# A change to a kernel

A Trainium2 kernel in raw Bass. Each change is traced through the code before it is run; then its result is given, and at the end why.

## The inputs

From the reference program:

~~~python
kernel_name = 'mk_conv_preact_d2_conv_nchw64_r2_238195'
~~~

The reference program's inputs, by name, type and shape:

~~~text
x: float32 [4, 32, 128, 128]
L0_conv_W_in: float32 [255, 32]
L0_conv_W_dw: float32 [85, 1, 3, 3]
L0_conv_fft_weight: float32 [85, 1, 1, 8, 5]
L0_conv_W_out: float32 [32, 85]
L1_conv_W_in: float32 [255, 32]
L1_conv_W_dw: float32 [85, 1, 3, 3]
L1_conv_fft_weight: float32 [85, 1, 1, 8, 5]
L1_conv_W_out: float32 [32, 85]
~~~

## The kernel

This version passes the check below. Parts that the changes do not touch are left out, as marked.

~~~python
from contextlib import ExitStack
import numpy as np
import concourse.bass as bass
import concourse.mybir as mybir
F32 = mybir.dt.float32
F16 = mybir.dt.float16
I32 = mybir.dt.int32
ALU = mybir.AluOpType
ACT = mybir.ActivationFunctionType
AX = mybir.AxisListType
RMAX = bass.bass_isa.ReduceOp.max
LAYERS = 2
B, C, H, W = 4, 32, 128, 128
HID = 85
P = 8
TH, TW = 8, 16
PIX = TH * TW
STRIPS = H // TH
TPS = W // TW
POS = STRIPS * TPS
SC = TH * (W + 2)
SW = TH * W
GC = B * HID
XS = 16.0
WS = 32.0
BS = 256.0
SS = XS * WS
UNROLL = 2 * TPS
EPS = 1e-5
MAIN, ALT, GATE, THIRD = range(4)
STACKS = 4
HI_ORDER = (0, -1, 1)
LO_ORDER = (0, -1, 1)
PASSES = [(MAIN, -1), (MAIN, 0), (MAIN, 1), (ALT, -1), (ALT, 0), (ALT, 1), (THIRD, -1)]
NPASS = len(PASSES)
PROJECTIONS = 2 * B + 3
TAPS = 11
PLACED = PROJECTIONS + TAPS
GROUPS = [(1, slice(MAIN, GATE + 1), 0, 0, 0), (0, slice(MAIN, ALT + 1), 0, -1, 0), (2, slice(MAIN, ALT + 1), 0, 1, 0),
          (0, slice(GATE, GATE + 1), 0, 0, 0), (3, slice(MAIN, GATE + 1, 2), 1, 0, 0),
          (0, slice(THIRD, THIRD + 1), 1, -1, 0), (1, slice(THIRD, THIRD + 1), 1, -1, 1),
          (2, slice(THIRD, THIRD + 1), 1, -1, 2), (3, slice(ALT, ALT + 1), 1, 1, 0)]
LOADS = [[(b, group) for b in range(B)] for group in GROUPS]
BY_DMA = LOADS[0] + LOADS[1] + LOADS[2] + LOADS[3] + LOADS[4] + LOADS[5]
BY_COPY = LOADS[6] + LOADS[7] + LOADS[8]
FIRST_BY_ACT = LOADS[3]
FIRST_BY_COPY = LOADS[5] + BY_COPY
FIRST_BY_DMA = LOADS[0] + LOADS[1] + LOADS[2] + LOADS[4]
FIRST_BY_POOL = FIRST_BY_DMA[2::3] + FIRST_BY_DMA[-1:]
FIRST_BY_SP = [load for load in FIRST_BY_DMA if load not in FIRST_BY_POOL]
def build(nc, x_in, w_in, w_dw, w_fft, w_out, basis, eye16, eye32, fold, y_out):
    ctx = ExitStack()
    with ctx:
        def sb(name, shape, dt=F32):
            return ctx.enter_context(nc.sbuf_tensor(name, shape, dt))
        def sem(name):
            return ctx.enter_context(nc.semaphore(name))
        x = sb("x", [128, H + 2, W])
        xn = sb("xn", [128, TH + 2, W])
        parts = [sb(f"parts{i}", [128, 2, 3, SC], F16) for i in range(2)]
        stack = [sb(f"stack{i}", [128, STACKS, B, SC], F16) for i in range(2)]
        bas = sb("bas", [128, 4, 128], F16)
        id16 = sb("id16", [128, 128], F16)
        id32 = sb("id32", [128, 128])
        fold_sb = sb("fold_sb", [P * (P // 2 + 1), 128])
        win = [sb(f"win{i}", [128, 3 * HID]) for i in range(LAYERS)]
        wdw = [sb(f"wdw{i}", [128, 9 * HID]) for i in range(LAYERS)]
        fft = [sb(f"fft{i}", [P * (P // 2 + 1), HID]) for i in range(LAYERS)]
        vh = sb("vh", [128, 9, HID], F16)
        vl = sb("vl", [128, 9, HID], F16)
        wh = sb("wh", [128, 3 * HID], F16)
        wl = sb("wl", [128, 3 * HID], F16)
# ... lines 73 to 75 left out
        p2 = sb("p2", [128, 2, LAYERS])
        ip2 = sb("ip2", [128, 2, LAYERS])
        cw = [sb(f"cw{i}", [128, NPASS, HID], F16) for i in range(LAYERS)]
        gw = [sb(f"gw{i}", [128, HID], F16) for i in range(LAYERS)]
        fw = [sb(f"fw{i}", [128, 2, GC], F16) for i in range(LAYERS)]
        weff = [sb(f"weff{i}", [128, HID]) for i in range(LAYERS)]
        wo = [sb(f"wo{i}", [HID, C]) for i in range(LAYERS)]
        gsc = [sb(f"gsc{i}", [128, 1]) for i in range(LAYERS)]
# ... lines 84 to 87 left out
        power = sb("power", [128, 1])
        nr = sb("nr", [128, 4])
        rstd = sb("rstd", [128, 1])
        xt = sb("xt", [128, 2, 256], F16)
        fh = sb("fh", [128, 2, 128], F16)
        fl = sb("fl", [128, 2, 128], F16)
        g = sb("g", [128, 2, GC])
        y32 = sb("y32", [128, 2, GC])
        yh = sb("yh", [128, 2, GC], F16)
# ... lines 97 to 99 left out
        def bank(name):
            return ctx.enter_context(nc.psum_tensor(name, [128, 512], F32))
        ps_s = [bank("ps_s0"), bank("ps_s1")]
        ps_g, ps_xt, ps_x, ps_z, ps_ft, ps_o = (bank(n) for n in ("ps_g", "ps_xt", "ps_x", "ps_z", "ps_ft", "ps_o"))
        s_const = sem("s_const")
        s_basis = sem("s_basis")
        s_w = [sem(f"s_w{i}") for i in range(LAYERS)]
        s_wo = sem("s_wo")
        s_x = [sem(f"s_x{i}") for i in range(STRIPS)]
        s_zero = sem("s_zero")
        s_idle = sem("s_idle")
        s_amax = sem("s_amax")
        s_all = sem("s_all")
        s_fold = sem("s_fold")
        s_chain = sem("s_chain")
        s_ready = sem("s_ready")
        s_scaled = sem("s_scaled")
        s_merged = sem("s_merged")
        s_wh = sem("s_wh")
        s_wl = sem("s_wl")
# ... lines 120 to 124 left out
        s_xn = sem("s_xn")
        s_xh = sem("s_xh")
        s_xl = sem("s_xl")
        s_stk = [sem(f"s_stk{i}") for i in range(2)]
        s_first = sem("s_first")
        s_acopy = sem("s_acopy")
        s_copy = sem("s_copy")
        s_xtp = sem("s_xtp")
        s_xt = sem("s_xt")
        s_fp = sem("s_fp")
        s_fh = sem("s_fh")
        s_fl = sem("s_fl")
        s_z = sem("s_z")
        s_y = sem("s_y")
        s_yh = sem("s_yh")
        s_yl = sem("s_yl")
        s_gate = sem("s_gate")
# ... lines 142 to 150 left out
        def need(eng, semaphore, value):
            if not isinstance(value, int) or value > 0:
                eng.wait_ge(semaphore, value)
        LEAD = 4
        FIRST = 4
        ITERS = (POS - LEAD - FIRST) // UNROLL
        TAIL = FIRST + ITERS * UNROLL
        def schedule(eng, step):
            for i in range(-LEAD, FIRST):
                step(i, 0, True)
            with eng.Fori(0, ITERS) as it:
                for i in range(FIRST, FIRST + UNROLL):
                    step(i, it, False)
            for i in range(TAIL, POS + 2):
                step(i, 0, True)
        def live(i, offset, edge):
            return not edge or 0 <= i + offset < POS
        def staged(i):
            if i < 0:
                return 1, i + LEAD
            s, part = (i // TPS + 1, 4) if i % TPS == 0 else (i // TPS + 2, i % TPS - 4)
            return s, part if part >= 0 and s < STRIPS else None
        def copied(i):
            thirds = (1, 3, 5)
            s, k = i // TPS + 1, i % TPS
            return s, thirds.index(k) if k in thirds and s < STRIPS and i > 0 else None
        def group_ap(s, load):
            b, (k, kinds, part, dy, dx) = load
            dst = stack[s % 2][C * k:C * k + C, kinds, b, 0:SC - TH * dx]
            src = parts[s % 2][C * b:C * b + C, part, 1 + dy, TH * dx:SC]
            return dst, src[:, None, :].broadcast_to([C, len(range(*kinds.indices(STACKS))), SC - TH * dx])
        def load_stacks(eng, l, s, loads, loaded):
            need(eng, s_s, l * POS + (s - 1) * TPS)
            waited = None
            for load in loads:
                part, dy = load[1][2:4]
                if (part, dy) != waited:
                    waited = (part, dy)
                    eng.wait_ge((s_xh, s_xl)[part], 3 * (l * STRIPS + s) + (HI_ORDER, LO_ORDER)[part].index(dy) + 1)
                dst, src = group_ap(s, load)
                eng.dma_start(dst, src).then_inc(loaded, 16)
        def store(sp, s):
            sp.wait_ge(s_res, (LAYERS - 1) * POS + (s + 1) * TPS)
            sp.dma_start(y_out[:, s * SW:(s + 1) * SW], x[:, 1 + TH * s:1 + TH * s + TH, :].rearrange("p r w -> p (r w)")).then_inc(s_out, 16)
        def load_weights(eng, l):
            for b in range(B):
                eng.dma_start(win[l][C * b:C * b + C, :], w_in[l]).then_inc(s_w[l], 16)
            eng.dma_start(wdw[l][:, :], w_dw[l].partition_broadcast(128)).then_inc(s_w[l], 16)
            eng.dma_start(fft[l][:, :], w_fft[l]).then_inc(s_w[l], 16)
        @block.sync
        def _(sp):
            for s in range(STRIPS):
                if s == 2:
                    load_weights(sp, 0)
                    sp.dma_start(fold_sb[:, :], fold).then_inc(s_basis, 16)
                if s == 4:
                    load_weights(sp, 1)
                sp.dma_start(x[:, 1 + TH * s:1 + TH * s + TH, :].rearrange("p r w -> p (r w)"), x_in[:, s * SW:(s + 1) * SW]).then_inc(s_x[s], 16)
            sp.dma_start(bas[:, :, :], basis).then_inc(s_const, 16)
            sp.dma_start(id16[:, :], eye16).then_inc(s_const, 16)
            sp.dma_start(id32[:, :], eye32).then_inc(s_const, 16)
            for l in range(LAYERS):
                sp.dma_start(wo[l][:, :], w_out[l]).then_inc(s_wo, 16)
            for l in range(LAYERS):
                for s in range(STRIPS):
# ... lines 216 to 218 left out
            for s in (STRIPS - 2, STRIPS - 1):
                store(sp, s)
            sp.wait_ge(s_out, 16 * STRIPS)
        @block.tensor
        def _(pe):
            mm = nc.tensor.matmul
            pe.wait_ge(s_basis, 16)
            for l in range(LAYERS):
                pe.wait_ge(s_w[l], 16 * (B + 2))
                mm((ps_x, ps_ft)[l][:, 0:HID], fold_sb[:, :], fft[l][:, :], start=True, stop=True).then_inc(s_fold, 1)
            pe.wait_ge(s_const, 48)
            for l in range(LAYERS):
                base = l * POS
                def step(i, it, edge, l=l, base=base):
                    n = base + i + UNROLL * it
                    sk = stack[(i // TPS) % 2]
                    s = ps_s[i % 2]
                    def pixels(kind, b, dx, rows=128):
                        col = TH * (1 + TW * (i % TPS) + dx)
                        return sk[0:rows, kind, b, col:col + PIX]
                    def conv(b):
                        for m, (kind, dx) in enumerate(PASSES):
                            rows = 3 * C if kind == THIRD else 128
                            mm(s[:, HID * b:HID * (b + 1)], pixels(kind, b, dx, rows), cw[l][0:rows, m, :],
                               start=(b == 0 and m == 0), stop=False)
                    def gate(images):
                        for b in images:
                            t = mm(ps_g[:, HID * b:HID * (b + 1)], pixels(GATE, b, 0), gw[l][:, :],
                                   start=(b == 0), stop=(b == B - 1))
                        return t
                    def stacks_loaded():
                        odd = (i // TPS) % 2
                        strips = l * (STRIPS // 2) + i // UNROLL + 1 + it
                        less = 0 if odd else (l + 1) * (len(BY_DMA) - len(FIRST_BY_SP))
                        pe.wait_ge(s_stk[odd], strips * (16 * len(BY_DMA)) - 16 * less)
                        more = (l + 1) * (len(FIRST_BY_COPY) - len(BY_COPY))
                        pe.wait_ge(s_copy, (l * STRIPS + i // TPS + 1 + 2 * it) * len(BY_COPY) + more)
                        if i == 0:
                            pe.wait_ge(s_first, (l + 1) * 16 * len(FIRST_BY_POOL))
                            pe.wait_ge(s_acopy, (l + 1) * len(FIRST_BY_ACT))
                    if live(i, 0, edge):
                        need(pe, s_f, n - 1)
                        if i % TPS == 0:
                            stacks_loaded()
                        if i == 0:
                            pe.wait_ge(s_ready, PLACED * (l + 1))
                            pe.wait_ge(s_wo, 16 * LAYERS)
                            pe.wait_ge(s_idle, 2)
                        conv(0)
                    if live(i, -2, edge):
                        k = i % 2
# ... lines 270 to 272 left out
                            t = nc.tensor.transpose(ps_ft[0:HID, b * 128:(b + 1) * 128],
                                                    f[:, k, HID * b:HID * (b + 1)], id32[:, :])
                        t.then_inc(s_ftp, 1)
                    if live(i, 4, edge):
                        if (i + 4) % TPS == 0:
                            strips = l * STRIPS + (i + 4) // TPS + 2 * it
                            pe.wait_ge(s_xh, 3 * strips + 1)
                            pe.wait_ge(s_xl, 3 * strips + 1)
                        need(pe, s_xt, n + 4)
                        col = TH * (1 + TW * ((i + 4) % TPS))
                        for part in range(2):
                            t = mm(ps_xt[:, 128 * part:128 * part + 128],
                                   parts[((i + 4) // TPS) % 2][:, part, 1, col:col + PIX], id16[:, :],
                                   start=(part == 0), stop=(part == 1))
                        t.then_inc(s_xtp, 1)
                    if live(i, 0, edge):
                        need(pe, s_gelu, n)
                        gate(range(B // 2))
                        conv(1)
                    if live(i, 3, edge):
                        k = (i + 3) % 2
                        need(pe, s_xt, n + 4)
                        need(pe, s_fh, n + 3)
                        need(pe, s_fl, n + 3)
                        mm(ps_x[:, 0:128], xt[:, k, 0:128], bas[:, 0, :], start=True, stop=False)
                        mm(ps_x[:, 0:128], xt[:, k, 0:128], bas[:, 1, :], start=False, stop=False)
                        mm(ps_x[:, 0:128], xt[:, k, 128:256], bas[:, 0, :], start=False, stop=True).then_inc(s_fp, 1)
                    if live(i, 0, edge):
                        gate(range(B // 2, B)).then_inc(s_gate, 1)
                        conv(2)
                    if live(i, 2, edge):
                        k = i % 2
                        if i == -2:
                            pe.wait_ge(s_ready, PLACED * l + PROJECTIONS)
                        need(pe, s_fh, n + 3)
                        need(pe, s_fl, n + 3)
                        need(pe, s_y, n + 2)
                        mm(ps_z[:, 0:GC], fh[:, k, :], fw[l][:, 0, :], start=True, stop=False)
                        mm(ps_z[:, 0:GC], fh[:, k, :], fw[l][:, 1, :], start=False, stop=False)
                        mm(ps_z[:, 0:GC], fl[:, k, :], fw[l][:, 0, :], start=False, stop=True).then_inc(s_z, 1)
                    if live(i, 0, edge):
                        conv(3)
                        k = i % 2
# ... lines 316 to 318 left out
                        need(pe, s_yl, n + 1)
                        mm(s[:, 0:GC], bas[:, 2, :], yl[:, k, :], start=False, stop=True).then_inc(s_s, 1)
                    if live(i, -2, edge):
                        k = i % 2
# ... lines 323 to 330 left out
        def _(act):
            def arrange(l):
                def hi_of_projection():
                    act.wait_ge(s_scaled, l + 1)
                    need(act, s_ready, PLACED * l)
                    need(act, s_wl, l)
                    nc.scalar.activation(wh[:, :], win[l][:, :], ACT.Copy).then_inc(s_wh, 1)
                def hi_of_taps():
                    act.wait_ge(s_merged, l + 1)
                    need(act, s_vl, l)
                    nc.scalar.activation(vh[:, :, :].rearrange("p t o -> p (t o)"), wdw[l][:, :], ACT.Copy).then_inc(s_vh, 1)
                def place(semaphore, count, copies):
                    act.wait_ge(s_wh, l + 1)
                    act.wait_ge(s_vh, l + 1)
                    act.wait_ge(semaphore, count)
                    for dst, src in copies:
                        nc.scalar.activation(dst, src, ACT.Copy).then_inc(s_ready, 1)
                def rows(group):
                    return slice(C * group, C * group + C)
                of_projections = [(fw[l][rows(b), part, HID * b:HID * b + HID], src[rows(b), HID:2 * HID])
                                  for part, src in enumerate((wh, wl)) for b in range(B)]
                of_projections += [(gw[l][rows(k), :], src[rows(k), 2 * HID:3 * HID])
                                   for k, src in ((0, wh), (1, wl), (3, wh))]
                of_taps = [(cw[l][rows(k), m:m + 3, :], src[rows(k), 3 * dy + 3:3 * dy + 6, :])
                           for m, sources in ((0, ((vh, -1), (vh, 0), (vh, 1), (vh, 0))),
                                              (3, ((vl, -1), (vl, 0), (vl, 1), (vh, 1))))
                           for k, (src, dy) in enumerate(sources)]
                of_taps += [(cw[l][rows(k), 6, :], vh[rows(k), k, :]) for k in range(3)]
                assert (len(of_projections), len(of_taps)) == (PROJECTIONS, TAPS)
                return [hi_of_projection, hi_of_taps,
                        lambda: place(s_wl, l + 1, of_projections[:PROJECTIONS // 2]),
                        lambda: place(s_wl, l + 1, of_projections[PROJECTIONS // 2:]),
                        lambda: place(s_vl, l + 1, of_taps[:TAPS // 3]),
                        lambda: place(s_vl, l + 1, of_taps[TAPS // 3:2 * TAPS // 3]),
                        lambda: place(s_vl, l + 1, of_taps[2 * TAPS // 3:])]
            act.wait_ge(s_zero, 6)
            for piece in arrange(0):
                piece()
            for l in range(LAYERS):
                base = l * POS
                pieces = arrange(1) if l == 0 else []
                def hi_part(s, it, dy, l=l):
                    act.wait_ge(s_xn, l * STRIPS + s + 2 * it + 1)
                    if dy == HI_ORDER[0]:
                        need(act, s_s, l * POS + (s - 2 + 2 * it) * TPS + 1 if l or s > 1 else 0)
                        need(act, s_xtp, l * POS + (s - 1 + 2 * it) * TPS)
                    nc.scalar.activation(
                        parts[s % 2][:, 0, 1 + dy, TH:TH + SW].rearrange("p (w r) -> p w r", r=TH),
                        xn[:, 1 + dy:1 + dy + TH, :].rearrange("p r w -> p w r"),
                        ACT.Copy).then_inc(s_xh, 1)
                for dy in HI_ORDER:
                    hi_part(0, 0, dy)
                def copy_group(k, l=l):
                    need(act, s_s, l * POS - TPS)
                    act.wait_ge(s_xh, 3 * l * STRIPS + 1)
                    dst, src = group_ap(0, FIRST_BY_ACT[k])
                    nc.scalar.activation(dst, src, ACT.Copy).then_inc(s_acopy, 1)
                copy_group(0)
                def step(i, it, edge, l=l, base=base, pieces=pieces):
                    n = base + i + UNROLL * it
                    if live(i, -2, edge):
                        need(act, s_ftp, n - 1)
                        need(act, s_o, n - 3)
                        nc.scalar.activation(ft[:, i % 2, :], ps_ft[0:HID, 0:B * 128], ACT.Copy).then_inc(s_ft, 1)
                    if live(i, 4, edge):
                        need(act, s_xtp, n + 5)
                        need(act, s_fp, n + 3)
                        nc.scalar.activation(xt[:, i % 2, :], ps_xt[:, 0:256], ACT.Copy).then_inc(s_xt, 1)
                    if live(i, 3, edge):
                        need(act, s_fp, n + 4)
                        need(act, s_z, n + 2)
                        nc.scalar.activation(fh[:, (i + 3) % 2, :], ps_x[:, 0:128], ACT.Copy,
                                             scale=1.0 / BS).then_inc(s_fh, 1)
                    if live(i, 0, edge):
                        need(act, s_gate, n + 1)
                        need(act, s_f, n - 1)
                        nc.scalar.activation(g[:, i % 2, :], ps_g[:, 0:GC], ACT.Gelu,
                                             scale=gsc[l][:, 0:1]).then_inc(s_gelu, 1)
                    if live(i, 2, edge):
                        need(act, s_y, n + 3)
                        need(act, s_s, n + 1)
                        nc.scalar.activation(yh[:, i % 2, :], y32[:, i % 2, :], ACT.Copy).then_inc(s_yh, 1)
                    if -LEAD < i < 0:
                        copy_group(i + LEAD)
                    s, part = staged(i)
                    if part in (1, 2, 3):
                        hi_part(s, it, HI_ORDER[part - 1])
                    if 0 < i - TAIL <= len(pieces):
                        pieces[i - TAIL - 1]()
# ... lines 420 to 435 left out
                def step(i, it, edge, base=base):
                    n = base + i + UNROLL * it
                    if live(i, 2, edge):
                        k = i % 2
                        need(pool, s_yh, n + 3)
                        need(pool, s_s, n + 1)
                        nc.gpsimd.tensor_tensor(yl[:, k, :], y32[:, k, :], yh[:, k, :],
                                                ALU.subtract).then_inc(s_yl, 1)
                schedule(pool, step)
        @block.vector
        def _(dve):
            links = [0]
            v = nc.vector
            def link(ins):
                links[0] += 1
                ins.then_inc(s_chain, 1)
                dve.wait_ge(s_chain, links[0])
            def maxima():
                for l in range(LAYERS):
                    dve.wait_ge(s_w[l], 16 * (B + 2))
                    for k, raw in enumerate((win[l], wdw[l], fft[l])):
                        rows = raw.shape[0]
                        last = v.tensor_reduce(amax[0:rows, k, l:l + 1], raw[:, :], AX.X, ALU.max,
                                               apply_absolute_value=True)
                last.then_inc(s_amax, 1)
# ... lines 461 to 470 left out
            def prepare(l):
                taps = wdw[l][:, :].rearrange("p (t o) -> p t o", t=9)
                def scale():
                    v.tensor_scalar(win[l][:, :], win[l][:, :], ip2[:, 0, l:l + 1], WS, ALU.mult,
                                    ALU.mult).then_inc(s_scaled, 1)
                def merge():
                    dve.wait_ge(s_scaled, l + 1)
                    v.scalar_tensor_tensor(taps, taps, ip2[:, 1, l:l + 1],
                                           win[l][:, None, 0:HID].broadcast_to([128, 9, HID]),
                                           ALU.mult, ALU.mult).then_inc(s_merged, 1)
                def lo_of_projection():
                    dve.wait_ge(s_wh, l + 1)
                    need(dve, s_ready, PLACED * l)
                    v.tensor_tensor(wl[:, :], win[l][:, :], wh[:, :], ALU.subtract).then_inc(s_wl, 1)
                def lo_of_taps():
                    dve.wait_ge(s_vh, l + 1)
                    v.tensor_tensor(vl[:, :, :], taps, vh[:, :, :], ALU.subtract).then_inc(s_vl, 1)
                return [scale, merge, lo_of_projection, lo_of_taps]
            def spectra():
                for l in range(LAYERS):
                    dve.wait_ge(s_fold, l + 1)
                    v.tensor_scalar(weff[l][:, :], (ps_x, ps_ft)[l][:, 0:HID], ip2[:, 1, l:l + 1], 1.0 / BS,
                                    ALU.mult, ALU.mult)
            for i in range(2):
                v.memset(parts[i][:, :, :, 0:TH], 0.0).then_inc(s_zero, 1)
                v.memset(parts[i][:, :, :, SC - TH:SC], 0.0).then_inc(s_zero, 1)
            for row in (0, H + 1):
                v.memset(x[:, row, :], 0.0)
            for l in range(LAYERS):
                v.memset(gw[l][:, :], 0.0)
                v.memset(fw[l][:, :, :], 0.0).then_inc(s_zero, 1)
            link(v.memset(amax[:, :, :], 0.0))
            def strip_stats(s, it=0):
                for h in range(2):
                    row = 1 + TH * s + TH // 2 * h + 2 * TH * it
                    last = v.bn_stats(st[:, bass.ds(2 * s + h + 4 * it, 1), :].rearrange("p a b -> p (a b)"),
                                      x[:, bass.ds(row, TH // 2), :].rearrange("p r w -> p (r w)"))
                return last
# ... lines 509 to 516 left out
            for l in range(LAYERS):
# ... lines 518 to 527 left out
                def norm(s, it, l=l):
                    need(dve, s_xl, 3 * (l * STRIPS + s - 1 + 2 * it))
                    v.tensor_scalar(xn[:, :, :], x[:, bass.ds(TH * s + 2 * TH * it, TH + 2), :], mv[:, 0:1],
                                    rstd[:, 0:1], ALU.subtract, ALU.mult).then_inc(s_xn, 1)
                def lo_part(s, it, dy, l=l):
                    dve.wait_ge(s_xh, 3 * (l * STRIPS + s + 2 * it) + HI_ORDER.index(dy) + 1)
                    part = parts[s % 2][:, :, 1 + dy, TH:TH + SW].rearrange("p a (w r) -> p a w r", r=TH)
                    v.tensor_tensor(part[:, 1], xn[:, 1 + dy:1 + dy + TH, :].rearrange("p r w -> p w r"),
                                    part[:, 0], ALU.subtract).then_inc(s_xl, 1)
                def copy_groups(s, it, loads, l=l):
                    if s == 0:
                        need(dve, s_s, l * POS - TPS)
                    dve.wait_ge(s_xh, 3 * (l * STRIPS + s + 1 + 2 * it))
                    dve.wait_ge(s_xl, 3 * (l * STRIPS + s + 1 + 2 * it))
                    for load in loads:
                        dst, src = group_ap(s, load)
                        v.tensor_copy(dst, src).then_inc(s_copy, 1)
                norm(0, 0)
                for dy in LO_ORDER:
                    lo_part(0, 0, dy)
                copy_groups(0, 0, FIRST_BY_COPY[:B])
                pieces = prepare(1) if l == 0 else []
                def step(i, it, edge, l=l, base=base, pieces=pieces):
                    n = base + i + UNROLL * it
                    if live(i, -1, edge):
                        k = (i - 1) % 2
                        need(dve, s_s, n)
                        need(dve, s_gelu, n)
                        if l + 1 < LAYERS and i % TPS == 2:
                            need(dve, s_res, n - 2)
                        need(dve, s_ftp, n - 2)
                        v.tensor_tensor(f[:, k, :], ps_s[k][:, 0:GC], g[:, k, :], ALU.mult).then_inc(s_f, 1)
                        if l + 1 < LAYERS and i % TPS == 2 and i > TPS:
                            strip_stats(i // TPS - 1, it)
                    if live(i, 3, edge):
                        k = (i + 3) % 2
                        need(dve, s_fh, n + 4)
                        need(dve, s_z, n + 2)
                        v.scalar_tensor_tensor(fl[:, k, :], ps_x[:, 0:128], 1.0 / BS, fh[:, k, :],
                                               ALU.mult, ALU.subtract).then_inc(s_fl, 1)
                    if live(i, 2, edge):
                        k = i % 2
                        need(dve, s_z, n + 3)
                        need(dve, s_yl, n + 1)
                        v.tensor_tensor(y32[:, k, :].rearrange("p (b o) -> p b o", b=B),
                                        ps_z[:, 0:GC].rearrange("p (b o) -> p b o", b=B),
                                        weff[l][:, None, :].broadcast_to([128, B, HID]),
                                        ALU.mult).then_inc(s_y, 1)
                    if live(i, -2, edge):
                        q = i - 2
                        need(dve, s_o, n - 1)
                        xv = x[:, bass.ds(1 + TH * (q // TPS) + 2 * TH * it, TH),
                               TW * (q % TPS):TW * (q % TPS) + TW].rearrange("p r w -> p w r")
                        v.scalar_tensor_tensor(xv, ps_o[:, 0:128].rearrange("p (w r) -> p w r", r=TH),
                                               osc[l][:, 0:1], xv, ALU.mult, ALU.add).then_inc(s_res, 1)
                    s, part = staged(i)
                    if part == 0:
                        norm(s, it)
                    elif part in (2, 3, 4):
                        lo_part(s, it, LO_ORDER[part - 2])
                    if -LEAD < i < 0:
                        copy_groups(0, 0, FIRST_BY_COPY[B * (i + LEAD):B * (i + LEAD + 1)])
                    s, third = copied(i)
                    if third is not None:
                        copy_groups(s, it, BY_COPY[B * third:B * (third + 1)])
                    if 0 <= i - TAIL < len(pieces):
                        pieces[i - TAIL]()
                schedule(dve, step)
                if l + 1 < LAYERS:
                    dve.wait_ge(s_res, base + POS)
                    link(strip_stats(STRIPS - 1))
def fourier():
# ... lines 600 to 618 left out
def constants():
    basis, sources = fourier()
# ... lines 621 to 625 left out
    packed = np.zeros((128, 4, 128), np.float16)
# ... lines 627 to 629 left out
    fold = np.zeros((P * (P // 2 + 1), 128), np.float32)
    for k, src in enumerate(sources):
        for kh, kw in src:
            fold[kh * (P // 2 + 1) + kw, [k, P * P + k]] += 1.0 / len(src)
    return {"basis": packed, "eye16": np.eye(128, dtype=np.float16), "eye32": np.eye(128, dtype=np.float32),
            "fold": fold}
def kernel(**inputs):
    import concourse.bacc as bacc
    from concourse.bass_utils import run_bass_kernel_spmd
    arrays = {"x": np.ascontiguousarray(np.asarray(inputs["x"]).reshape(B * C, H * W))}
    for l in range(LAYERS):
        raw = {k: np.asarray(inputs[f"L{l}_conv_{k}"]) for k in ("W_in", "W_dw", "fft_weight", "W_out")}
        arrays[f"w_in{l}"] = np.ascontiguousarray(raw["W_in"].T)
        arrays[f"w_dw{l}"] = np.ascontiguousarray(raw["W_dw"].reshape(HID, 9).T.reshape(9 * HID))
        arrays[f"w_fft{l}"] = np.ascontiguousarray(raw["fft_weight"].reshape(HID, -1).T)
        arrays[f"w_out{l}"] = np.ascontiguousarray(raw["W_out"].T)
    arrays.update(constants())
    nc = bacc.Bacc("TRN2", target_bir_lowering=False, num_devices=1)
    ap = {k: nc.dram_tensor("in_" + k, a.shape, mybir.dt.from_np(a.dtype), kind="ExternalInput").ap()
          for k, a in arrays.items()}
    y = nc.dram_tensor("out_y", (B * C, H * W), F32, kind="ExternalOutput").ap()
    per_layer = [[ap[f"{k}{l}"] for l in range(LAYERS)] for k in ("w_in", "w_dw", "w_fft", "w_out")]
    build(nc, ap["x"], *per_layer, ap["basis"], ap["eye16"], ap["eye32"], ap["fold"], y)
    got = run_bass_kernel_spmd(nc, [{"in_" + k: a for k, a in arrays.items()}], core_ids=[0])
    return got.results[0]["out_y"].reshape(B, C, H, W)
~~~

## The check

Each version is built for the chip and then run in the instruction-level simulator with its race detector on. The run must end, and the outputs must be finite and agree with the reference within bounds. A version can fail by a data race, a semaphore race, a deadlock, NaN or inf, wrong values, a read of memory that it has not written, or a refusal by the build. The simulator fills memory that was never written with NaN and refuses most reads of bytes that still belong to an earlier tile.

## Change 1, to the kernel above

~~~diff
--- before.py
+++ after.py
@@ -24,6 +24,7 @@
 XS = 16.0
 WS = 32.0
 BS = 256.0
+US = 1 / 128
 SS = XS * WS
 UNROLL = 2 * TPS
 EPS = 1e-5
@@ -33,7 +34,7 @@
 LO_ORDER = (0, -1, 1)
 PASSES = [(MAIN, -1), (MAIN, 0), (MAIN, 1), (ALT, -1), (ALT, 0), (ALT, 1), (THIRD, -1)]
 NPASS = len(PASSES)
-PROJECTIONS = 2 * B + 3
+PROJECTIONS = 3
 TAPS = 11
 PLACED = PROJECTIONS + TAPS
 GROUPS = [(1, slice(MAIN, GATE + 1), 0, 0, 0), (0, slice(MAIN, ALT + 1), 0, -1, 0), (2, slice(MAIN, ALT + 1), 0, 1, 0),
@@ -41,14 +42,17 @@
           (0, slice(THIRD, THIRD + 1), 1, -1, 0), (1, slice(THIRD, THIRD + 1), 1, -1, 1),
           (2, slice(THIRD, THIRD + 1), 1, -1, 2), (3, slice(ALT, ALT + 1), 1, 1, 0)]
 LOADS = [[(b, group) for b in range(B)] for group in GROUPS]
-BY_DMA = LOADS[0] + LOADS[1] + LOADS[2] + LOADS[3] + LOADS[4] + LOADS[5]
+PLAIN = LOADS[0] + LOADS[3] + LOADS[4]
+def parted(loads):
+    return [load for load in loads if load in PLAIN], [load for load in loads if load not in PLAIN]
+BY_DMA = PLAIN + LOADS[1] + LOADS[2] + LOADS[5]
 BY_COPY = LOADS[6] + LOADS[7] + LOADS[8]
 FIRST_BY_ACT = LOADS[3]
 FIRST_BY_COPY = LOADS[5] + BY_COPY
-FIRST_BY_DMA = LOADS[0] + LOADS[1] + LOADS[2] + LOADS[4]
+FIRST_BY_DMA = LOADS[0] + LOADS[1] + LOADS[4] + LOADS[2]
 FIRST_BY_POOL = FIRST_BY_DMA[2::3] + FIRST_BY_DMA[-1:]
 FIRST_BY_SP = [load for load in FIRST_BY_DMA if load not in FIRST_BY_POOL]
-def build(nc, x_in, w_in, w_dw, w_fft, w_out, basis, eye16, eye32, fold, y_out):
+def build(nc, x_in, w_in, w_dw, w_fft, w_out, basis, eye32, fold, y_out):
     ctx = ExitStack()
     with ctx:
         def sb(name, shape, dt=F32):
@@ -60,7 +64,6 @@
         parts = [sb(f"parts{i}", [128, 2, 3, SC], F16) for i in range(2)]
         stack = [sb(f"stack{i}", [128, STACKS, B, SC], F16) for i in range(2)]
         bas = sb("bas", [128, 4, 128], F16)
-        id16 = sb("id16", [128, 128], F16)
         id32 = sb("id32", [128, 128])
         fold_sb = sb("fold_sb", [P * (P // 2 + 1), 128])
         win = [sb(f"win{i}", [128, 3 * HID]) for i in range(LAYERS)]
@@ -76,8 +79,7 @@
         p2 = sb("p2", [128, 2, LAYERS])
         ip2 = sb("ip2", [128, 2, LAYERS])
         cw = [sb(f"cw{i}", [128, NPASS, HID], F16) for i in range(LAYERS)]
-        gw = [sb(f"gw{i}", [128, HID], F16) for i in range(LAYERS)]
-        fw = [sb(f"fw{i}", [128, 2, GC], F16) for i in range(LAYERS)]
+        pw = [sb(f"pw{i}", [128, 2, HID], F16) for i in range(LAYERS)]
         weff = [sb(f"weff{i}", [128, HID]) for i in range(LAYERS)]
         wo = [sb(f"wo{i}", [HID, C]) for i in range(LAYERS)]
         gsc = [sb(f"gsc{i}", [128, 1]) for i in range(LAYERS)]
@@ -88,9 +90,8 @@
         power = sb("power", [128, 1])
         nr = sb("nr", [128, 4])
         rstd = sb("rstd", [128, 1])
-        xt = sb("xt", [128, 2, 256], F16)
-        fh = sb("fh", [128, 2, 128], F16)
-        fl = sb("fl", [128, 2, 128], F16)
+        uh = sb("uh", [128, 2, GC], F16)
+        ul = sb("ul", [128, 2, GC], F16)
         g = sb("g", [128, 2, GC])
         y32 = sb("y32", [128, 2, GC])
         yh = sb("yh", [128, 2, GC], F16)
@@ -100,7 +101,8 @@
         def bank(name):
             return ctx.enter_context(nc.psum_tensor(name, [128, 512], F32))
         ps_s = [bank("ps_s0"), bank("ps_s1")]
-        ps_g, ps_xt, ps_x, ps_z, ps_ft, ps_o = (bank(n) for n in ("ps_g", "ps_xt", "ps_x", "ps_z", "ps_ft", "ps_o"))
+        ps_u = [bank("ps_u0"), bank("ps_u1")]
+        ps_g, ps_z, ps_ft, ps_o = (bank(n) for n in ("ps_g", "ps_z", "ps_ft", "ps_o"))
         s_const = sem("s_const")
         s_basis = sem("s_basis")
         s_w = [sem(f"s_w{i}") for i in range(LAYERS)]
@@ -111,6 +113,7 @@
         s_amax = sem("s_amax")
         s_all = sem("s_all")
         s_fold = sem("s_fold")
+        s_weff = sem("s_weff")
         s_chain = sem("s_chain")
         s_ready = sem("s_ready")
         s_scaled = sem("s_scaled")
@@ -125,15 +128,13 @@
         s_xn = sem("s_xn")
         s_xh = sem("s_xh")
         s_xl = sem("s_xl")
-        s_stk = [sem(f"s_stk{i}") for i in range(2)]
-        s_first = sem("s_first")
+        s_stk = [[sem(f"s_stk_{kind}{i}") for kind in ("gate", "conv")] for i in range(2)]
+        s_first = [sem(f"s_first_{kind}") for kind in ("gate", "conv")]
         s_acopy = sem("s_acopy")
         s_copy = sem("s_copy")
-        s_xtp = sem("s_xtp")
-        s_xt = sem("s_xt")
-        s_fp = sem("s_fp")
-        s_fh = sem("s_fh")
-        s_fl = sem("s_fl")
+        s_u = sem("s_u")
+        s_uh = sem("s_uh")
+        s_ul = sem("s_ul")
         s_z = sem("s_z")
         s_y = sem("s_y")
         s_yh = sem("s_yh")
@@ -188,7 +189,7 @@
                     waited = (part, dy)
                     eng.wait_ge((s_xh, s_xl)[part], 3 * (l * STRIPS + s) + (HI_ORDER, LO_ORDER)[part].index(dy) + 1)
                 dst, src = group_ap(s, load)
-                eng.dma_start(dst, src).then_inc(loaded, 16)
+                eng.dma_start(dst, src).then_inc(loaded[load not in PLAIN], 16)
         def store(sp, s):
             sp.wait_ge(s_res, (LAYERS - 1) * POS + (s + 1) * TPS)
             sp.dma_start(y_out[:, s * SW:(s + 1) * SW], x[:, 1 + TH * s:1 + TH * s + TH, :].rearrange("p r w -> p (r w)")).then_inc(s_out, 16)
@@ -207,7 +208,6 @@
                     load_weights(sp, 1)
                 sp.dma_start(x[:, 1 + TH * s:1 + TH * s + TH, :].rearrange("p r w -> p (r w)"), x_in[:, s * SW:(s + 1) * SW]).then_inc(s_x[s], 16)
             sp.dma_start(bas[:, :, :], basis).then_inc(s_const, 16)
-            sp.dma_start(id16[:, :], eye16).then_inc(s_const, 16)
             sp.dma_start(id32[:, :], eye32).then_inc(s_const, 16)
             for l in range(LAYERS):
                 sp.dma_start(wo[l][:, :], w_out[l]).then_inc(s_wo, 16)
@@ -225,45 +225,42 @@
             pe.wait_ge(s_basis, 16)
             for l in range(LAYERS):
                 pe.wait_ge(s_w[l], 16 * (B + 2))
-                mm((ps_x, ps_ft)[l][:, 0:HID], fold_sb[:, :], fft[l][:, :], start=True, stop=True).then_inc(s_fold, 1)
-            pe.wait_ge(s_const, 48)
+                mm(ps_u[l][:, 0:HID], fold_sb[:, :], fft[l][:, :], start=True, stop=True).then_inc(s_fold, 1)
+            pe.wait_ge(s_const, 32)
             for l in range(LAYERS):
                 base = l * POS
                 def step(i, it, edge, l=l, base=base):
                     n = base + i + UNROLL * it
-                    sk = stack[(i // TPS) % 2]
                     s = ps_s[i % 2]
-                    def pixels(kind, b, dx, rows=128):
+                    def pixels(kind, i, b, dx, rows=128):
                         col = TH * (1 + TW * (i % TPS) + dx)
-                        return sk[0:rows, kind, b, col:col + PIX]
+                        return stack[(i // TPS) % 2][0:rows, kind, b, col:col + PIX]
                     def conv(b):
                         for m, (kind, dx) in enumerate(PASSES):
                             rows = 3 * C if kind == THIRD else 128
-                            mm(s[:, HID * b:HID * (b + 1)], pixels(kind, b, dx, rows), cw[l][0:rows, m, :],
+                            mm(s[:, HID * b:HID * (b + 1)], pixels(kind, i, b, dx, rows), cw[l][0:rows, m, :],
                                start=(b == 0 and m == 0), stop=False)
-                    def gate(images):
+                    def project(bank, which, i, images):
                         for b in images:
-                            t = mm(ps_g[:, HID * b:HID * (b + 1)], pixels(GATE, b, 0), gw[l][:, :],
+                            t = mm(bank[:, HID * b:HID * (b + 1)], pixels(GATE, i, b, 0), pw[l][:, which, :],
                                    start=(b == 0), stop=(b == B - 1))
                         return t
-                    def stacks_loaded():
-                        odd = (i // TPS) % 2
-                        strips = l * (STRIPS // 2) + i // UNROLL + 1 + it
-                        less = 0 if odd else (l + 1) * (len(BY_DMA) - len(FIRST_BY_SP))
-                        pe.wait_ge(s_stk[odd], strips * (16 * len(BY_DMA)) - 16 * less)
-                        more = (l + 1) * (len(FIRST_BY_COPY) - len(BY_COPY))
-                        pe.wait_ge(s_copy, (l * STRIPS + i // TPS + 1 + 2 * it) * len(BY_COPY) + more)
-                        if i == 0:
-                            pe.wait_ge(s_first, (l + 1) * 16 * len(FIRST_BY_POOL))
-                            pe.wait_ge(s_acopy, (l + 1) * len(FIRST_BY_ACT))
+                    def stacks_loaded(s, conv):
+                        strips = l * (STRIPS // 2) + s // 2 + 1 + it
+                        usual, first = len(parted(BY_DMA)[conv]), len(parted(FIRST_BY_SP)[conv])
+                        less = 0 if s % 2 else (l + 1) * (usual - first)
+                        pe.wait_ge(s_stk[s % 2][conv], strips * (16 * usual) - 16 * less)
+                        if s == 0:
+                            pe.wait_ge(s_first[conv], (l + 1) * 16 * len(parted(FIRST_BY_POOL)[conv]))
                     if live(i, 0, edge):
                         need(pe, s_f, n - 1)
                         if i % TPS == 0:
-                            stacks_loaded()
+                            stacks_loaded(i // TPS, 1)
+                            more = (l + 1) * (len(FIRST_BY_COPY) - len(BY_COPY))
+                            pe.wait_ge(s_copy, (l * STRIPS + i // TPS + 1 + 2 * it) * len(BY_COPY) + more)
                         if i == 0:
                             pe.wait_ge(s_ready, PLACED * (l + 1))
                             pe.wait_ge(s_wo, 16 * LAYERS)
-                            pe.wait_ge(s_idle, 2)
                         conv(0)
                     if live(i, -2, edge):
                         k = i % 2
@@ -273,43 +270,32 @@
                             t = nc.tensor.transpose(ps_ft[0:HID, b * 128:(b + 1) * 128],
                                                     f[:, k, HID * b:HID * (b + 1)], id32[:, :])
                         t.then_inc(s_ftp, 1)
-                    if live(i, 4, edge):
-                        if (i + 4) % TPS == 0:
-                            strips = l * STRIPS + (i + 4) // TPS + 2 * it
-                            pe.wait_ge(s_xh, 3 * strips + 1)
-                            pe.wait_ge(s_xl, 3 * strips + 1)
-                        need(pe, s_xt, n + 4)
-                        col = TH * (1 + TW * ((i + 4) % TPS))
-                        for part in range(2):
-                            t = mm(ps_xt[:, 128 * part:128 * part + 128],
-                                   parts[((i + 4) // TPS) % 2][:, part, 1, col:col + PIX], id16[:, :],
-                                   start=(part == 0), stop=(part == 1))
-                        t.then_inc(s_xtp, 1)
                     if live(i, 0, edge):
                         need(pe, s_gelu, n)
-                        gate(range(B // 2))
+                        project(ps_g, 1, i, range(B // 2))
                         conv(1)
                     if live(i, 3, edge):
-                        k = (i + 3) % 2
-                        need(pe, s_xt, n + 4)
-                        need(pe, s_fh, n + 3)
-                        need(pe, s_fl, n + 3)
-                        mm(ps_x[:, 0:128], xt[:, k, 0:128], bas[:, 0, :], start=True, stop=False)
-                        mm(ps_x[:, 0:128], xt[:, k, 0:128], bas[:, 1, :], start=False, stop=False)
-                        mm(ps_x[:, 0:128], xt[:, k, 128:256], bas[:, 0, :], start=False, stop=True).then_inc(s_fp, 1)
+                        if (i + 3) % TPS == 0:
+                            stacks_loaded((i + 3) // TPS, 0)
+                        if i == -3:
+                            pe.wait_ge(s_acopy, (l + 1) * len(FIRST_BY_ACT))
+                            pe.wait_ge(s_idle, 2)
+                            pe.wait_ge(s_ready, PLACED * l + PROJECTIONS)
+                            pe.wait_ge(s_weff, LAYERS)
+                        need(pe, s_uh, n + 2)
+                        need(pe, s_ul, n + 2)
+                        project(ps_u[(i + 3) % 2], 0, i + 3, range(B)).then_inc(s_u, 1)
                     if live(i, 0, edge):
-                        gate(range(B // 2, B)).then_inc(s_gate, 1)
+                        project(ps_g, 1, i, range(B // 2, B)).then_inc(s_gate, 1)
                         conv(2)
                     if live(i, 2, edge):
                         k = i % 2
-                        if i == -2:
-                            pe.wait_ge(s_ready, PLACED * l + PROJECTIONS)
-                        need(pe, s_fh, n + 3)
-                        need(pe, s_fl, n + 3)
+                        need(pe, s_uh, n + 3)
                         need(pe, s_y, n + 2)
-                        mm(ps_z[:, 0:GC], fh[:, k, :], fw[l][:, 0, :], start=True, stop=False)
-                        mm(ps_z[:, 0:GC], fh[:, k, :], fw[l][:, 1, :], start=False, stop=False)
-                        mm(ps_z[:, 0:GC], fl[:, k, :], fw[l][:, 0, :], start=False, stop=True).then_inc(s_z, 1)
+                        mm(ps_z[:, 0:GC], bas[:, 0, :], uh[:, k, :], start=True, stop=False)
+                        mm(ps_z[:, 0:GC], bas[:, 1, :], uh[:, k, :], start=False, stop=False)
+                        need(pe, s_ul, n + 3)
+                        mm(ps_z[:, 0:GC], bas[:, 0, :], ul[:, k, :], start=False, stop=True).then_inc(s_z, 1)
                     if live(i, 0, edge):
                         conv(3)
                         k = i % 2
@@ -347,10 +333,8 @@
                         nc.scalar.activation(dst, src, ACT.Copy).then_inc(s_ready, 1)
                 def rows(group):
                     return slice(C * group, C * group + C)
-                of_projections = [(fw[l][rows(b), part, HID * b:HID * b + HID], src[rows(b), HID:2 * HID])
-                                  for part, src in enumerate((wh, wl)) for b in range(B)]
-                of_projections += [(gw[l][rows(k), :], src[rows(k), 2 * HID:3 * HID])
-                                   for k, src in ((0, wh), (1, wl), (3, wh))]
+                of_projections = [(pw[l][rows(k), :, :], src[rows(k), HID:3 * HID].rearrange("p (a o) -> p a o", a=2))
+                                  for k, src in ((0, wh), (1, wl), (3, wh))]
                 of_taps = [(cw[l][rows(k), m:m + 3, :], src[rows(k), 3 * dy + 3:3 * dy + 6, :])
                            for m, sources in ((0, ((vh, -1), (vh, 0), (vh, 1), (vh, 0))),
                                               (3, ((vl, -1), (vl, 0), (vl, 1), (vh, 1))))
@@ -358,8 +342,7 @@
                 of_taps += [(cw[l][rows(k), 6, :], vh[rows(k), k, :]) for k in range(3)]
                 assert (len(of_projections), len(of_taps)) == (PROJECTIONS, TAPS)
                 return [hi_of_projection, hi_of_taps,
-                        lambda: place(s_wl, l + 1, of_projections[:PROJECTIONS // 2]),
-                        lambda: place(s_wl, l + 1, of_projections[PROJECTIONS // 2:]),
+                        lambda: place(s_wl, l + 1, of_projections),
                         lambda: place(s_vl, l + 1, of_taps[:TAPS // 3]),
                         lambda: place(s_vl, l + 1, of_taps[TAPS // 3:2 * TAPS // 3]),
                         lambda: place(s_vl, l + 1, of_taps[2 * TAPS // 3:])]
@@ -373,7 +356,6 @@
                     act.wait_ge(s_xn, l * STRIPS + s + 2 * it + 1)
                     if dy == HI_ORDER[0]:
                         need(act, s_s, l * POS + (s - 2 + 2 * it) * TPS + 1 if l or s > 1 else 0)
-                        need(act, s_xtp, l * POS + (s - 1 + 2 * it) * TPS)
                     nc.scalar.activation(
                         parts[s % 2][:, 0, 1 + dy, TH:TH + SW].rearrange("p (w r) -> p w r", r=TH),
                         xn[:, 1 + dy:1 + dy + TH, :].rearrange("p r w -> p w r"),
@@ -392,15 +374,11 @@
                         need(act, s_ftp, n - 1)
                         need(act, s_o, n - 3)
                         nc.scalar.activation(ft[:, i % 2, :], ps_ft[0:HID, 0:B * 128], ACT.Copy).then_inc(s_ft, 1)
-                    if live(i, 4, edge):
-                        need(act, s_xtp, n + 5)
-                        need(act, s_fp, n + 3)
-                        nc.scalar.activation(xt[:, i % 2, :], ps_xt[:, 0:256], ACT.Copy).then_inc(s_xt, 1)
                     if live(i, 3, edge):
-                        need(act, s_fp, n + 4)
+                        k = (i + 3) % 2
+                        need(act, s_u, n + 4)
                         need(act, s_z, n + 2)
-                        nc.scalar.activation(fh[:, (i + 3) % 2, :], ps_x[:, 0:128], ACT.Copy,
-                                             scale=1.0 / BS).then_inc(s_fh, 1)
+                        nc.scalar.activation(uh[:, k, :], ps_u[k][:, 0:GC], ACT.Copy, scale=US).then_inc(s_uh, 1)
                     if live(i, 0, edge):
                         need(act, s_gate, n + 1)
                         need(act, s_f, n - 1)
@@ -489,16 +467,15 @@
             def spectra():
                 for l in range(LAYERS):
                     dve.wait_ge(s_fold, l + 1)
-                    v.tensor_scalar(weff[l][:, :], (ps_x, ps_ft)[l][:, 0:HID], ip2[:, 1, l:l + 1], 1.0 / BS,
-                                    ALU.mult, ALU.mult)
+                    v.tensor_scalar(weff[l][:, :], ps_u[l][:, 0:HID], ip2[:, 1, l:l + 1], 1.0 / (BS * BS * US),
+                                    ALU.mult, ALU.mult).then_inc(s_weff, 1)
             for i in range(2):
                 v.memset(parts[i][:, :, :, 0:TH], 0.0).then_inc(s_zero, 1)
                 v.memset(parts[i][:, :, :, SC - TH:SC], 0.0).then_inc(s_zero, 1)
             for row in (0, H + 1):
                 v.memset(x[:, row, :], 0.0)
             for l in range(LAYERS):
-                v.memset(gw[l][:, :], 0.0)
-                v.memset(fw[l][:, :, :], 0.0).then_inc(s_zero, 1)
+                v.memset(pw[l][:, :, :], 0.0).then_inc(s_zero, 1)
             link(v.memset(amax[:, :, :], 0.0))
             def strip_stats(s, it=0):
                 for h in range(2):
@@ -561,10 +538,10 @@
                             strip_stats(i // TPS - 1, it)
                     if live(i, 3, edge):
                         k = (i + 3) % 2
-                        need(dve, s_fh, n + 4)
+                        need(dve, s_uh, n + 4)
                         need(dve, s_z, n + 2)
-                        v.scalar_tensor_tensor(fl[:, k, :], ps_x[:, 0:128], 1.0 / BS, fh[:, k, :],
-                                               ALU.mult, ALU.subtract).then_inc(s_fl, 1)
+                        v.scalar_tensor_tensor(ul[:, k, :], ps_u[k][:, 0:GC], US, uh[:, k, :],
+                                               ALU.mult, ALU.subtract).then_inc(s_ul, 1)
                     if live(i, 2, edge):
                         k = i % 2
                         need(dve, s_z, n + 3)
@@ -631,7 +608,7 @@
     for k, src in enumerate(sources):
         for kh, kw in src:
             fold[kh * (P // 2 + 1) + kw, [k, P * P + k]] += 1.0 / len(src)
-    return {"basis": packed, "eye16": np.eye(128, dtype=np.float16), "eye32": np.eye(128, dtype=np.float32),
+    return {"basis": packed, "eye32": np.eye(128, dtype=np.float32),
             "fold": fold}
 def kernel(**inputs):
     import concourse.bacc as bacc
@@ -649,6 +626,6 @@
           for k, a in arrays.items()}
     y = nc.dram_tensor("out_y", (B * C, H * W), F32, kind="ExternalOutput").ap()
     per_layer = [[ap[f"{k}{l}"] for l in range(LAYERS)] for k in ("w_in", "w_dw", "w_fft", "w_out")]
-    build(nc, ap["x"], *per_layer, ap["basis"], ap["eye16"], ap["eye32"], ap["fold"], y)
+    build(nc, ap["x"], *per_layer, ap["basis"], ap["eye32"], ap["fold"], y)
     got = run_bass_kernel_spmd(nc, [{"in_" + k: a for k, a in arrays.items()}], core_ids=[0])
     return got.results[0]["out_y"].reshape(B, C, H, W)
~~~

### Trace

1. The hunks, in order.
- Constants: `US = 1 / 128` is added and `PROJECTIONS` goes from 11 to 3, so `PLACED` becomes 14.
- Loads: `PLAIN` and `parted` are new. `BY_DMA` and `FIRST_BY_DMA` are reordered.
- Buffers: `id16`, `gw`, `fw`, `xt`, `fh`, `fl` go. `pw`, `uh`, `ul` arrive.
- PSUM: `ps_xt`, `ps_x` become `ps_u[0]`, `ps_u[1]`.
- Semaphores: `s_weff`, `s_u`, `s_uh`, `s_ul` are new. `s_stk` and `s_first` are split into gate and conv. The `s_xtp`, `s_xt`, `s_fp`, `s_fh`, `s_fl` set goes.
- `load_stacks` picks its semaphore by `load not in PLAIN`. The constants wait drops from 48 to 32.
- PE: the transpose stage at `i+4` goes. A projection of position `i+3` out of the GATE stack comes in, and the waits on `s_acopy` and `s_idle` move from `i == 0` to `i == -3`. The z matmuls take `bas` as first operand.
- ACT: three placements, a `uh` evacuation, and the `s_xtp` wait removed from `hi_part`. DVE: `spectra`, the memsets and `ul`.
- Host: `eye16` is dropped.

2. PSUM space. The banks are `ps_s0`, `ps_s1`, `ps_u0`, `ps_u1`, `ps_g`, `ps_z`, `ps_ft`, `ps_o`: eight of 2 KiB, exactly the eight there are. GC = 340 fp32 = 1360 bytes fits in one. In SBUF the removed `fw` and `xt` outweigh `uh` and `ul`, roughly; growth is small.

3. Constants wait. `s_const` is now incremented by `bas` and `id32`, 2 × 16 = 32, matching `pe.wait_ge(s_const, 32)`. That closes.

4. Placement. `pw[l][rows(k), :, :]` is [32, 2, 85], and its source `src[rows(k), HID:3 * HID]` rearranged is [32, 2, 85]. Index 0 holds columns 85..169 (frequency branch) and index 1 holds 170..254 (gate). Groups 0, 1, 3 get wh, wl, wh against stack rows hi, hi, lo. Group 2 stays zero from the `pw` memset. Does the `s_zero` count still hold? Four increments from `parts` and two from `pw` make 6, equal to `act.wait_ge(s_zero, 6)`.

5. Split DMA counts for strip 0. `FIRST_BY_DMA` has 16 entries: L0 at 0..3, L1 at 4..7, L4 at 8..11, L2 at 12..15. Pool takes 2, 5, 8, 11, 14, 15, of which 2, 8, 11 are plain. SP takes 0, 1, 3, 4, 6, 7, 9, 10, 12, 13, of which 0, 1, 3, 9, 10 are plain. The gate wait is `strips * (16 * usual) - 16 * less` = 192 − 16 × 7 = 80 = 5 × 16, and `s_first[0]` is awaited at 48 = 3 × 16. Conv: usual 12, first 5, again 80, with `s_first[1]` at 48. All reachable. The callers of `load_stacks` are in left-out lines. For a middle trip, i = 13, it = 0: s = 2, strips = 2, gate wait 384 − 112 = 272 = 80 + 192, right.

6. Moved wait on `s_acopy`. Who increments it, and when? The printed increments are in `copy_group(k)`, one per call: `nc.scalar.activation(dst, src, ACT.Copy).then_inc(s_acopy, 1)`. `copy_group(0)` runs before `schedule`. The others come from the unchanged lines
`if -LEAD < i < 0:` / `copy_group(i + LEAD)`, so k = 1 at i = −3, k = 2 at i = −2, k = 3 at i = −1. They stand near the end of ACT's step, after the ft, uh, gelu and yh parts.

7. PE by hand, layer 0. Step −4: `live(-4, 3)` is −1, not live; nothing is issued there now. Step −3: `live(-3, 3)` is 0, live. `(i + 3) % TPS == 0` gives `stacks_loaded(0, 0)`. Then `i == -3` gives `pe.wait_ge(s_acopy, (l + 1) * len(FIRST_BY_ACT))`, which is `s_acopy >= 4`, since `LOADS[3]` has B = 4 entries. Only past that wait does `project(ps_u[0], 0, 0, range(B)).then_inc(s_u, 1)` issue, the first increment of `s_u`.

8. ACT by hand, layer 0. Before the schedule `s_acopy` is 1. Step −4: `live(-4, 3)` and `live(-4, 2)` fail, `-LEAD < -4` is false, and `staged(-4)` is (1, 0), so nothing is issued. Step −3: `live(-3, 3)` holds, n = −3, and `need(act, s_u, n + 4)` is `s_u >= 1`. This stands ahead of `copy_group(1)` in the same step.

9. Does the pair close into a cycle? PE needs `s_acopy >= 4` before raising `s_u` to 1. ACT needs `s_u >= 1` before `copy_group(1)`, `(2)` and `(3)` can take `s_acopy` from 1 to 4. The Trainium skill's PSUM page describes the ScalarE queue as strict FIFO, so the later copies cannot pass the blocked wait and activation.

10. Could another engine release it? DVE's copies increment `s_copy`. Its `ul` waits `s_uh >= 1`, which ACT would raise only after `s_u`. The left-out lines near Pool are not visible, but the old wait at `i == 0` asked for exactly the four that `copy_group` makes, and `FIRST_BY_ACT` is consumed by no other printed line. In the old code step −3 of ACT waited on `s_xtp` and `s_fp`, which PE fed from `parts` and `xt` with no `s_acopy` wait, so the copies at −3..−1 came in time for i = 0. Moving the consumer to −3 without moving the copies makes the loop.

11. Remaining places. WAR on `ps_u[k]`: PE at position n+3 waits `s_uh` and `s_ul` at n+2, which covers position n+1, the same bank. ACT and DVE reads of one bank are ordered by `need(dve, s_uh, n + 4)`. The removed `s_xtp` wait in `hi_part` guarded PE's reads of `parts`, which no longer exist. The stack copiers of strip s−2 are still covered by the `s_s` wait, because PE passes the stack waits first.

12. `spectra` reads `ps_u[l]` before the first projection, which is held by `pe.wait_ge(s_weff, LAYERS)`; two increments are made. The factor `1.0 / (BS * BS * US)` carries one BS for each use of the basis and undoes US, while the old form had 1/BS in `fh` and 1/BS in `weff`. This agrees; the basis layout itself lies in left-out lines. Nothing here fails earlier than the cycle.

13. Weighing. No build rule is broken by the printed operands, and no unordered pair was found before PE reaches step −3. The wait cycle between `s_acopy >= 4` on PE and `s_u >= 1` on ACT does not depend on timing: every schedule halts at step −3 of layer 0. The forecast is a deadlock.

Verdict before the run: it deadlocks (chance of passing: 3 in 100).

### Result

The version deadlocked.

~~~text
DeadlockException: Deadlock detected!
simulate(): machine quiescent with 15 timeline(s) still parked — deadlock:
  Core 0: ACT waits for PE, PE waits for ACT.
  The program has branches, so an instruction said to be still to come may never run.
  Core 0: ACT is stuck at I-5308 (Activation, kernel.py:381): s_u (Sem149) is 0 and must be >= 1. PE I-1063 (Matmult, kernel.py:245) would add 1, but c
~~~

## Trying a fix

Step 9 found it: ACT's parked `s_u` wait at 0, needing 1, stands before `copy_group(1)`, while PE wants `s_acopy >= 4` before `s_u` rises. The message is cut at PE. The repair issues all four copies before `schedule`; their inputs are ready there, and PE needs them at step −3.

~~~diff
--- before.py
+++ after.py
@@ -368,5 +368,6 @@
                     dst, src = group_ap(0, FIRST_BY_ACT[k])
                     nc.scalar.activation(dst, src, ACT.Copy).then_inc(s_acopy, 1)
-                copy_group(0)
+                for k in range(len(FIRST_BY_ACT)):
+                    copy_group(k)
                 def step(i, it, edge, l=l, base=base, pieces=pieces):
                     n = base + i + UNROLL * it
@@ -389,6 +390,4 @@
                         need(act, s_s, n + 1)
                         nc.scalar.activation(yh[:, i % 2, :], y32[:, i % 2, :], ACT.Copy).then_inc(s_yh, 1)
-                    if -LEAD < i < 0:
-                        copy_group(i + LEAD)
                     s, part = staged(i)
                     if part in (1, 2, 3):
~~~

The four copies wait only on `s_xh`, already raised by ACT's `hi_part(0, 0, dy)`, and in layer 1 on `s_s >= 120`, reached within layer 0. PE then gets `s_acopy` 4, or 8, before ACT needs `s_u`. Counts stay the same. The risk is a second fault behind the deadlock, likely in left-out callers of `load_stacks` or in numbers; the printed counts and buffer reuses close. Chance of passing: 88 in 100.

The patched version passed the check.

The run confirms the cause within the check: with all four copies ahead of `schedule`, PE's count of 4, or 8 in layer 1, no longer needs an `s_u` that PE raises only after that wait. The patch cures the fault, and the projection at `i + 3` stays. It gives up interleaving three copies with ACT's steps -3 to -1; `uh` at -3 now comes behind all four. The patched version was not run on a chip.

## Why change 1 failed

The deciding rule is program order on both engines: a wait holds back the later increments of its own engine. The Trainium skill's PSUM page calls ScalarE's queue strict FIFO, so a chip would hang too (not run). Before the change the copies stood at the same steps, but their wait stood at `i == 0`, and PE's earlier stages did not read the stack.

The trace in hindsight. Steps 7 to 9 decided it, and they hold. One aside is false: step 2 says of SBUF that "growth is small", but the printed buffers shrink, from 5364 bytes per partition removed (`id16`, `gw`, `fw`, `xt`, `fh`, `fl`) to 3400 added (`pw`, `uh`, `ul`). It does not touch the verdict. The failing run settles step 10's doubt whether unseen Pool lines could release the wait. It left steps 11 and 12 untested, which concern orders and values past the halt; the patched version ran through them and passed. Step 5 rested partly on the left-out callers of `load_stacks`, and step 12 on the left-out basis layout; that pass agrees with both readings.

To carry over. When a pipeline change moves a consumer and its wait to an earlier step, list the producer's increments by step and check that none stands behind a wait which only that consumer's output can meet, directly or through other engines.
